# A change to a kernel

A Trainium2 kernel in Tile for eight cores. Each change is traced through the code before it is run; then its result is given, and at the end why.

## The inputs

From the reference program:

~~~python
kernel_name = 'mk_decoder_postln_d1_seqx_r4_5c9d6a'
~~~

The reference program's inputs, by name, type and shape, before any split over the cores:

~~~text
x: bfloat16 [16, 256, 256]
ctx_1024: bfloat16 [16, 77, 256]
L0_attn_W_qkv: bfloat16 [256, 768]
L0_attn_W_out: bfloat16 [256, 256]
L0_xattn_Wq: bfloat16 [256, 256]
L0_xattn_bq: bfloat16 [256]
L0_xattn_Wk: bfloat16 [256, 256]
L0_xattn_bk: bfloat16 [256]
L0_xattn_Wv: bfloat16 [256, 256]
L0_xattn_bv: bfloat16 [256]
L0_xattn_Wo: bfloat16 [256, 256]
L0_xattn_bo: bfloat16 [256]
L0_ffn_router_w: bfloat16 [256, 14]
L0_ffn_w1: bfloat16 [14, 256, 512]
L0_ffn_b1: bfloat16 [14, 512]
L0_ffn_w2: bfloat16 [14, 512, 256]
L0_ffn_b2: bfloat16 [14, 256]
~~~

## The kernel

This version passes the check below.

~~~python
import numpy as np
import ml_dtypes
from concourse import mybir, bass
from concourse.libnrt import (
    logical_to_physical_core_id,
    PhysicalAddress,
    get_dma_mask_from_physical,
)
F32 = mybir.dt.float32
BF = mybir.dt.bfloat16
I16 = mybir.dt.int16
I32 = mybir.dt.int32
U32 = mybir.dt.uint32
A = mybir.AluOpType
AF = mybir.ActivationFunctionType
X = mybir.AxisListType.X
NE = 14
BLK = 64
NS = NE * BLK
ND = 7
NSLOT = NS + BLK * ND
def input_shard_spec():
    c = ("core_a", "core_b", "hbm")
    return {"x": (c, None, None), "ctx_1024": (c, None, None)}
def _consts():
    p = np.arange(128)
    keys = [t for t in range(128) if t % 2 == (t // 16) % 2]
    parts = {
        "ident": np.eye(128),
        "sel": p[:, None] == np.array(keys)[None, :],
        "mk8": np.repeat(p[:, None] // 16 == np.arange(8)[None, :], 64, axis=1),
        "tri": (p[:, None] < p[None, :]),
        "mv8": np.repeat(p[:, None] // 13 == np.arange(8)[None, :], 17, axis=1),
        "h2": p[:, None] // 64 == np.arange(2)[None, :],
    }
    off, cols, arrs = {}, 0, []
    for k, v in parts.items():
        v = np.asarray(v, np.float32)
        off[k] = (cols, v.shape[1])
        cols += v.shape[1]
        arrs.append(v)
    blob = np.concatenate(arrs, axis=1).astype(ml_dtypes.bfloat16)
    r = np.arange(16)
    rows = np.concatenate([
        np.where(r[:, None] == np.arange(1024)[None, :] // 64, -1.0, 0.0),
        np.where(r[:, None] == np.arange(208)[None, :] // 13, -1.0, 0.0),
        np.repeat(r[:, None] == np.arange(NE)[None, :], BLK, axis=1),
    ], axis=1).astype(ml_dtypes.bfloat16)
    f = np.zeros((128, 64), np.float32)
    f[:, 0:14] = np.arange(14)[None, :]
    f[:, 14:21] = 64 * np.arange(1, 8)[None, :]
    f[:, 21:28] = np.arange(7)[None, :]
    f[:, 42] = 1e-5
    f[:, 43] = p
    for j in range(11):
        f[:, 44 + j] = p + 128 * j
    it = np.broadcast_to(np.arange(NSLOT, dtype=np.int16)[None, :], (128, NSLOT))
    return off, blob, rows, f, np.ascontiguousarray(it)
def kernel(tc, ins, outs):
    nc = tc.nc
    out = outs[0]
    PE, V, S, G = nc.tensor, nc.vector, nc.scalar, nc.gpsimd
    off, blob, rows, fconst, iot = _consts()
    d_blob = nc.inline_tensor(blob, name="cblob")
    d_rows = nc.inline_tensor(rows, name="crows")
    d_f = nc.inline_tensor(fconst, name="cf32")
    d_it = nc.inline_tensor(iot, name="ciota")
    with (
        tc.tile_pool(name="sb", bufs=1) as sb,
        tc.tile_pool(name="wk", bufs=4) as wk,
        tc.tile_pool(name="sm", bufs=8) as sm,
        tc.tile_pool(name="ps", bufs=8, space=bass.MemoryType.PSUM) as ps,
    ):
        sa_cm = tc.tile_pool(name="sa", bufs=1)
        sa = sa_cm.__enter__()
        def bank(dt=F32):
            return ps.tile([128, 512 if dt == F32 else 1024], dt, tag="b", name="bank")
        x_sb = sa.tile([128, 4, 256], BF, name="x_sb")
        wqkv = sa.tile([128, 2, 768], BF, name="wqkv")
        cb = sb.tile([128, blob.shape[1]], BF, name="cb")
        rowc = sb.tile([128, rows.shape[1]], BF, name="rowc")
        cf = sb.tile([128, 64], F32, name="cf")
        ctx = sa.tile([128, 2, 256], BF, name="ctx")
        wout = sa.tile([128, 2, 256], BF, name="wout")
        wx = sa.tile([128, 4, 2, 256], BF, name="wx")
        brow = sa.tile([128, 256], BF, name="brow")
        rw = sb.tile([128, 2, 14], BF, name="rw")
        b1 = sb.tile([128, 512], BF, name="b1")
        b2 = sb.tile([128, 256], BF, name="b2")
        it = sb.tile([128, NSLOT], I16, name="it")
        w1 = sb.tile([128, NE, 2, 512], BF, name="w1")
        w2 = sb.tile([128, NE, 4, 256], BF, name="w2")
        wd1 = sb.tile([128, ND, 2, 512], BF, name="wd1")
        wd2 = sb.tile([128, ND, 4, 256], BF, name="wd2")
        ones = sb.tile([128, 128], BF, name="ones")
        VB = sa.tile([128, 4, 8, 2, 17], BF, name="VB")
        CVA = sa.tile([128, 2, 8, 2, 17], BF, name="CVA")
        CVB = sa.tile([128, 2, 2, 8, 17], BF, name="CVB")
        mxs = sa.tile([128, 4, 128], BF, name="mxs")
        mxc = sa.tile([128, 4, 128], BF, name="mxc")
        nc.sync.dma_start(x_sb[:], ins["x"].rearrange("b (s p) d -> p (b s) d", p=128))
        nc.scalar.dma_start(cb[:], d_blob[:, :])
        nc.sync.dma_start(wqkv[:], ins["L0_attn_W_qkv"].rearrange("(c p) f -> p c f", p=128))
        S.preload_act_table_set("natural_log_exp_and_others")
        V.memset(rowc[:], 0.0)
        V.memset(mxs[:], 0.0)
        V.memset(VB[:], 0.0)
        V.memset(ones[:], 1.0)
        G.memset(brow[:], 0.0)
        G.memset(mxc[:], 0.0)
        G.memset(CVA[:], 0.0)
        G.memset(b1[:], 0.0)
        G.memset(b2[:], 0.0)
        nc.sync.dma_start(rowc[0:16], d_rows[:, :])
        nc.sync.dma_start(cf[:], d_f[:, :])
        nc.sync.dma_start(ctx[0:77], ins["ctx_1024"].rearrange("b s d -> s b d"))
        for i, n in ((1, "Wk"), (2, "Wv"), (0, "Wq"), (3, "Wo")):
            if i == 3:
                nc.sync.dma_start(wout[:], ins["L0_attn_W_out"].rearrange("(c p) f -> p c f", p=128))
            nc.sync.dma_start(wx[:, i], ins["L0_xattn_" + n].rearrange("(c p) f -> p c f", p=128))
        for i, n in enumerate(("bq", "bk", "bv", "bo")):
            nc.sync.dma_start(brow[i:i + 1], ins["L0_xattn_" + n][:].unsqueeze(0))
        nc.sync.dma_start(rw[:], ins["L0_ffn_router_w"].rearrange("(c p) f -> p c f", p=128))
        nc.sync.dma_start(it[:], d_it[:, :])
        nc.sync.dma_start(b1[0:14], ins["L0_ffn_b1"][:, :])
        nc.sync.dma_start(b2[0:14], ins["L0_ffn_b2"][:, :])
        for g in range(2):
            es = slice(g * 7, g * 7 + 7)
            nc.sync.dma_start(w1[:, es], ins["L0_ffn_w1"][es].rearrange("e (c p) f -> p e c f", p=128))
            nc.sync.dma_start(w2[:, es], ins["L0_ffn_w2"][es].rearrange("e (c p) f -> p e c f", p=128))
        def C(k):
            o, n = off[k]
            return cb[:, o:o + n]
        ident, tri, sel = C("ident"), C("tri"), C("sel")
        mk8 = C("mk8").rearrange("p (h k) -> p h k", h=8)
        selA, selB, ind = rowc[:, 0:1024], rowc[:, 1024:1232], rowc[:, 1232:1232 + NS]
        iota14, thr, iota7, zeros14 = cf[:, 0:14], cf[:, 14:21], cf[:, 21:28], cf[:, 28:42]
        eps, pidx = cf[:, 42:43], cf[:, 43:44]
        xT = sa.tile([128, 2, 512], BF, name="xT")
        xkT = sa.tile([128, 2, 4, 64], BF, name="xkT")
        qT = sa.tile([128, 2, 512], BF, name="qT")
        kT = sa.tile([128, 2, 4, 64], BF, name="kT")
        KB = sa.tile([128, 2, 4, 8, 64], BF, name="KB")
        ctxT = sa.tile([128, 2, 2, 77], BF, name="ctxT")
        ctxB = sa.tile([128, 2, 2, 8, 13], BF, name="ctxB")
        wxT = sa.tile([128, 4, 2, 256], BF, name="wxT")
        bT = sa.tile([128, 2, 4], F32, name="bT")
        ckT = sa.tile([128, 2, 2, 77], BF, name="ckT")
        CKA = sa.tile([128, 2, 2, 8, 64], BF, name="CKA")
        CKB = sa.tile([128, 2, 2, 8, 13], BF, name="CKB")
        x1 = sa.tile([128, 4, 256], BF, name="x1")
        x1T = sa.tile([128, 2, 512], BF, name="x1T")
        cqT = sa.tile([128, 2, 512], BF, name="cqT")
        x2 = sb.tile([128, 4, 256], BF, name="x2")
        x2T = sb.tile([128, 2, 512], BF, name="x2T")
        xk_ps = bank()
        for t in range(4):
            for c in range(2):
                PE.matmul(xk_ps[:, c * 256 + t * 64:c * 256 + (t + 1) * 64], x_sb[:, t, c * 128:(c + 1) * 128], sel,
                          start=True, stop=True)
        V.tensor_copy(xkT[:].rearrange("p c s k -> p (c s k)"), xk_ps[:])
        xp = bank(BF)
        for c in range(2):
            for t in range(4):
                PE.transpose(xp[:, c * 512 + t * 128:c * 512 + (t + 1) * 128], x_sb[:, t, c * 128:(c + 1) * 128], ident)
            S.copy(xT[:, c, :], xp[:, c * 512:(c + 1) * 512])
        k_ps = bank()
        for m in range(2):
            for c in range(2):
                PE.matmul(k_ps[:, m * 256:(m + 1) * 256], wqkv[:, c, 256 + m * 128:256 + (m + 1) * 128],
                          xkT[:, c].rearrange("p s k -> p (s k)"), start=c == 0, stop=c == 1)
        V.tensor_copy(kT[:].rearrange("p m s k -> p (m s k)"), k_ps[:])
        for m in range(2):
            q_ps = bank()
            for c in range(2):
                PE.matmul(q_ps[:], wqkv[:, c, m * 128:(m + 1) * 128], xT[:, c, :], start=c == 0, stop=c == 1)
            S.copy(qT[:, m, :], q_ps[:])
        for s in range(4):
            V.tensor_tensor(KB[:, :, s], kT[:, :, s].unsqueeze(2).to_broadcast([128, 2, 8, 64]),
                            mk8.unsqueeze(1).to_broadcast([128, 2, 8, 64]), A.mult)
        v_ps = bank()
        for s in range(4):
            for w in range(2):
                for c in range(2):
                    PE.matmul(v_ps[w * 64:(w + 1) * 64, s * 128:(s + 1) * 128], xkT[:, c, s, :],
                              wqkv[:, c, 512:768].rearrange("p (r h d) -> p r h d", h=2, d=16)[:, :, w, :],
                              start=c == 0, stop=c == 1)
        for w in range(2):
            pr = slice(w * 64, (w + 1) * 64)
            for s in range(4):
                (S.copy if w else V.tensor_copy)(
                    VB[pr, s, :, w, 0:16], v_ps[pr, s * 128:(s + 1) * 128].rearrange("p (r d) -> p r d", d=16))
            V.memset(VB[pr, :, :, w, 16], 1.0)
            G.memset(CVA[pr, :, :, w, 16], 1.0)
        def cross_prep():
            cp = bank(BF)
            for b in range(2):
                for c in range(2):
                    PE.transpose(cp[:, (c * 2 + b) * 78:(c * 2 + b) * 78 + 77], ctx[0:77, b, c * 128:(c + 1) * 128], ident[0:77, 0:77])
            for c in range(2):
                PE.transpose(cp[:, 512 + c * 128:512 + (c + 1) * 128], brow[:, c * 128:(c + 1) * 128], ident)
            S.copy(ctxT[:].rearrange("p c b k -> p (c b) k"), cp[:, 0:312].rearrange("p (g k) -> p g k", k=78)[:, :, 0:77])
            V.tensor_copy(bT[:], cp[:, 512:768].rearrange("p (c k) -> p c k", c=2)[:, :, 0:4])
            yield
            for c in range(2):
                V.tensor_copy(ctxB[:, c], ctxT[:, c, :, 64:77].unsqueeze(2).to_broadcast([128, 2, 8, 13]))
            for n, i in enumerate((1, 2, 0, 3)):
                wp = bank(BF)
                for c in range(2):
                    for e in range(2):
                        PE.transpose(wp[:, c * 256 + e * 128:c * 256 + (e + 1) * 128], wx[:, i, e, c * 128:(c + 1) * 128], ident)
                S.copy(wxT[:, i].rearrange("p c e -> p (c e)"), wp[:, 0:512])
                if n == 0:
                    yield
                    ck_ps = bank()
                    for m in range(2):
                        for c in range(2):
                            PE.matmul(ck_ps[:, m * 154:(m + 1) * 154], wxT[:, 1, c, m * 128:(m + 1) * 128],
                                      ctxT[:, c].rearrange("p b k -> p (b k)"), start=c == 0, stop=c == 1)
                    for m in range(2):
                        V.tensor_scalar(ckT[:, m].rearrange("p b k -> p (b k)"), ck_ps[:, m * 154:(m + 1) * 154],
                                        bT[:, m, 1:2], None, A.add)
                    for m in range(2):
                        V.tensor_tensor(CKA[:, m], ckT[:, m, :, 0:64].unsqueeze(2).to_broadcast([128, 2, 8, 64]),
                                        mk8.unsqueeze(1).to_broadcast([128, 2, 8, 64]), A.mult)
                        V.tensor_tensor(CKB[:, m], ckT[:, m, :, 64:77].unsqueeze(2).to_broadcast([128, 2, 8, 13]),
                                        mk8[:, :, 0:13].unsqueeze(1).to_broadcast([128, 2, 8, 13]), A.mult)
                if n == 1:
                    yield
                    v_ps = bank()
                    for b in range(2):
                        for w in range(2):
                            o = v_ps[w * 64:(w + 1) * 64, b * 128:(b + 1) * 128]
                            vw = lambda a: a.rearrange("p (r h d) -> p r h d", h=2, d=16)[:, :, w, :]
                            for c in range(2):
                                PE.matmul(o, ctxT[:, c, b, 0:64], vw(wxT[:, 2, c, :]), start=c == 0, stop=False)
                            PE.matmul(o, ind[:, 128:192], vw(brow[:]), start=False, stop=True)
                    for b in range(2):
                        for w in range(2):
                            pr = slice(w * 64, (w + 1) * 64)
                            (S.copy if w else V.tensor_copy)(
                                CVA[pr, b, :, w, 0:16], v_ps[pr, b * 128:(b + 1) * 128].rearrange("p (r d) -> p r d", d=16))
                    v_ps = bank()
                    for b in range(2):
                        o = v_ps[0:104, b * 256:(b + 1) * 256]
                        for c in range(2):
                            PE.matmul(o, ctxB[:, c, b].rearrange("p w k -> p (w k)"), wxT[:, 2, c, :], start=c == 0, stop=False)
                        PE.matmul(o, ind[:, 128:129].to_broadcast([128, 104]), brow[:], start=False, stop=True)
                        V.tensor_tensor(CVB[0:104, b, :, :, 0:16], o.rearrange("p (r h d) -> p r h d", h=8, d=16),
                                        mv8[:, :, 0:16].unsqueeze(1).to_broadcast([104, 2, 8, 16]), A.mult)
                        V.tensor_copy(CVB[0:104, b, :, :, 16], mv8[:, :, 16].unsqueeze(1).to_broadcast([104, 2, 8]))
                yield
        def layernorm(src, dst, act):
            st = sm.tile([128, 6], F32, name="st")
            mv = sm.tile([128, 2], F32, name="mv")
            ve = sm.tile([128, 1], F32, name="ve")
            rs = sm.tile([128, 1], F32, name="rs")
            V.bn_stats(st[:], src)
            V.bn_aggr(mv[:], st[:])
            S.activation(ve[:], mv[:, 1:2], AF.Ln, bias=eps)
            S.activation(rs[:], ve[:], AF.Exp, scale=-0.5)
            if act:
                ng = sm.tile([128, 1], F32, name="ng")
                nb = sm.tile([128, 1], F32, name="nb")
                V.tensor_scalar(ng[:], mv[:, 0:1], -1.0, None, A.mult)
                S.activation(nb[:], rs[:], AF.Copy, scale=ng[:])
                S.activation(dst, src, AF.Identity, bias=nb[:], scale=rs[:])
            else:
                V.tensor_scalar(dst, src, mv[:, 0:1], rs[:], A.subtract, A.mult)
        def transpose2(src, dst):
            tp = bank(BF)
            for c in range(2):
                PE.transpose(tp[:, c * 128:(c + 1) * 128], src[:, c * 128:(c + 1) * 128], ident)
            S.copy(dst, tp[:, 0:256].rearrange("p (c t) -> p c t", c=2))
        def max_rows(mx):
            mt_ps = bank(BF)
            PE.transpose(mt_ps[:, 0:128], mx, ident)
            mt = sm.tile([128, 128], BF, name="mt")
            S.copy(mt[:], mt_ps[:, 0:128])
            return mt
        def attn_out(o_ps):
            ov = o_ps[:, 0:272].rearrange("p (h d) -> p h d", d=17)
            rc = sm.tile([128, 16], F32, name="rc")
            V.reciprocal(rc[:], ov[:, :, 16])
            y = wk.tile([128, 256], BF, name="y")
            V.tensor_tensor(y[:].rearrange("p (h d) -> p h d", d=16), ov[:, :, 0:16],
                            rc[:].unsqueeze(2).to_broadcast([128, 16, 16]), A.mult)
            return y
        def project(yT, res, wo, bias):
            z = bank()
            PE.matmul(z[:, 0:256], ident, res, start=True, stop=False)
            if bias:
                PE.matmul(z[:, 0:256], ind[:, 192:193].to_broadcast([128, 128]), brow[:], start=False, stop=False)
            for c in range(2):
                PE.matmul(z[:, 0:256], yT[:, c, :], wo(c), start=False, stop=c == 1)
            return z
        oh = sb.tile([128, 4, 14], BF, name="oh")
        ohT = sb.tile([14, 4, 128], BF, name="ohT")
        idx = sb.tile([128, 4, 8], U32, name="idx")
        a64 = sb.tile([128, 4], F32, name="a64")
        rk = sb.tile([128, 4], F32, name="rk")
        sumexp = sb.tile([128, 4], F32, name="sumexp")
        wgt = sb.tile([128, 4], F32, name="wgt")
        Sst = sb.tile([128, 4, NS], BF, name="Sst")
        Sov = sb.tile([128, 4, 64 * ND], BF, name="Sov")
        mv8 = C("mv8")[0:104].rearrange("p (h d) -> p h d", h=8)
        last_exp = [None]
        def after(inst, prev):
            tc.add_manual_dep(
                inst.ins, prev.ins.name,
                mybir.DependencyInfo(mybir.DependencyClass.NoSync, mybir.DependencyReason.DATA),
                reason="table load order")
        def tile_steps(t):
            b = t // 2
            tok = slice(t * 128, (t + 1) * 128)
            for m in range(2):
                s_ps = bank()
                PE.matmul(s_ps[:], qT[:, m, tok], KB[:, m, t].rearrange("p h k -> p (h k)"), start=True, stop=True)
                V.tensor_reduce(mxs[:, t, m * 8:(m + 1) * 8], s_ps[:].rearrange("p (h k) -> p h k", k=64), X, A.max)
            yield
            mt = max_rows(mxs[:, t, :])
            yield
            P = wk.tile([128, 10, 128], BF, name="P")
            for m in range(2):
                t_ps = bank()
                for r in range(4):
                    o = t_ps[:, r * 128:(r + 1) * 128]
                    h0 = m * 8 + 2 * r
                    PE.matmul(o, KB[:, m, t, 2 * r:2 * r + 2, :].rearrange("p h k -> p (h k)"), qT[:, m, tok], start=True, stop=False)
                    PE.matmul(o, selA[:, h0 * 64:(h0 + 2) * 64], mt[:], start=False, stop=True)
                S.activation(P[:, m * 4:(m + 1) * 4, :].rearrange("p r q -> p (r q)"), t_ps[:], AF.Exp, scale=0.25)
            yield
            o_ps = bank()
            for r in range(8):
                PE.matmul(o_ps[:, r * 34:(r + 1) * 34], P[:, r, :], VB[:, t, r].rearrange("p h d -> p (h d)"), start=True, stop=True)
            y = attn_out(o_ps)
            yield
            yT = wk.tile([128, 2, 128], BF, name="yT")
            transpose2(y, yT[:])
            yield
            z = project(yT, x_sb[:, t, :], lambda c: wout[:, c, :], False)
            layernorm(z[:, 0:256], x1[:, t, :], False)
            yield
            transpose2(x1[:, t, :], x1T[:, :, tok])
            yield
            cq_ps = bank()
            for m in range(2):
                o = cq_ps[:, m * 128:(m + 1) * 128]
                for c in range(2):
                    PE.matmul(o, wxT[:, 0, c, m * 128:(m + 1) * 128], x1T[:, c, tok], start=c == 0, stop=c == 1)
            for m in range(2):
                S.activation(cqT[:, m, tok], cq_ps[:, m * 128:(m + 1) * 128], AF.Identity, bias=bT[:, m, 0:1])
            yield
            mxb = sm.tile([128, 16], BF, name="cmxb")
            sb_ps = bank()
            for m in range(2):
                s_ps = bank()
                PE.matmul(s_ps[:], cqT[:, m, tok], CKA[:, m, b].rearrange("p h k -> p (h k)"), start=True, stop=True)
                PE.matmul(sb_ps[:, m * 104:(m + 1) * 104], cqT[:, m, tok], CKB[:, m, b].rearrange("p h k -> p (h k)"), start=True, stop=True)
                V.tensor_reduce(mxc[:, t, m * 8:(m + 1) * 8], s_ps[:].rearrange("p (h k) -> p h k", k=64), X, A.max)
            V.tensor_reduce(mxb[:], sb_ps[:, 0:208].rearrange("p (h k) -> p h k", k=13), X, A.max)
            V.tensor_tensor(mxc[:, t, 0:16], mxc[:, t, 0:16], mxb[:], A.max)
            yield
            mt = max_rows(mxc[:, t, :])
            yield
            P = wk.tile([128, 10, 128], BF, name="P")
            for m in range(2):
                t_ps = bank()
                for r in range(4):
                    o = t_ps[:, r * 128:(r + 1) * 128]
                    h0 = m * 8 + 2 * r
                    PE.matmul(o, CKA[:, m, b, 2 * r:2 * r + 2, :].rearrange("p h k -> p (h k)"), cqT[:, m, tok], start=True, stop=False)
                    PE.matmul(o, selA[:, h0 * 64:(h0 + 2) * 64], mt[:], start=False, stop=True)
                S.activation(P[:, m * 4:(m + 1) * 4, :].rearrange("p r q -> p (r q)"), t_ps[:], AF.Exp, scale=0.25)
            t_ps = bank()
            for m in range(2):
                o = t_ps[0:104, m * 128:(m + 1) * 128]
                PE.matmul(o, CKB[:, m, b].rearrange("p h k -> p (h k)"), cqT[:, m, tok], start=True, stop=False)
                PE.matmul(o, selB[:, m * 104:(m + 1) * 104], mt[:], start=False, stop=True)
            S.activation(P[0:104, 8:10, :].rearrange("p r q -> p (r q)"), t_ps[0:104, 0:256], AF.Exp, scale=0.25)
            yield
            o_ps = bank()
            for m in range(2):
                PE.matmul(o_ps[:, m * 136:(m + 1) * 136], P[0:104, 8 + m, :], CVB[0:104, b, m].rearrange("p h d -> p (h d)"), start=True, stop=False, skip_group_check=True)
                for r in range(4 * m, 4 * m + 4):
                    PE.matmul(o_ps[:, r * 34:(r + 1) * 34], P[:, r, :], CVA[:, b, r].rearrange("p h d -> p (h d)"), start=False, stop=r == 4 * m + 3, skip_group_check=True)
            y = attn_out(o_ps)
            yield
            yT = wk.tile([128, 2, 128], BF, name="yT")
            transpose2(y, yT[:])
            yield
            z = project(yT, x1[:, t, :], lambda c: wxT[:, 3, c, :], True)
            layernorm(z[:, 0:256], x2[:, t, :], True)
            yield
            transpose2(x2[:, t, :], x2T[:, :, tok])
            yield
            lg_ps = bank()
            for c in range(2):
                PE.matmul(lg_ps[:, 0:14], x2T[:, c, tok], rw[:, c, :], start=c == 0, stop=c == 1)
            lg = lg_ps[:, 0:14]
            m8 = sm.tile([128, 8], F32, name="m8")
            nm = sm.tile([128, 1], F32, name="nm")
            V.max(m8[:], lg)
            V.max_index(idx[:, t, :], m8[:], lg)
            V.tensor_scalar(oh[:, t, :], iota14, idx[:, t, 0:1], None, A.is_equal)
            V.tensor_scalar(nm[:], m8[:, 0:1], -1.0, None, A.mult)
            V.tensor_scalar(a64[:, t:t + 1], idx[:, t, 0:1], 64.0, None, A.mult)
            ex = sm.tile([128, 14], F32, name="ex")
            last_exp[0] = S.activation(ex[:], lg, AF.Exp, bias=nm[:], accum_out=sumexp[:, t:t + 1])
            yield
            rk_ps = bank()
            for j in range(t):
                PE.matmul(rk_ps[:, 0:14], ones[:], oh[:, j, :], start=j == 0, stop=False)
            PE.matmul(rk_ps[:, 0:14], tri, oh[:, t, :], start=t == 0, stop=True)
            rj = sm.tile([128, 14], F32, name="rj")
            V.scalar_tensor_tensor(rj[:], rk_ps[:, 0:14], 1.0, oh[:, t, :], A.mult, A.mult, accum_out=rk[:, t:t + 1])
            fl = sm.tile([128, 1], F32, name="fl")
            V.tensor_scalar(fl[:], rk[:, t:t + 1], float(BLK), 4096.0, A.is_ge, A.mult)
            sl = sm.tile([128, 1], F32, name="sl")
            V.scalar_tensor_tensor(sl[:], rk[:, t:t + 1], a64[:, t:t + 1], fl[:], A.add, A.add)
            V.tensor_scalar(Sst[:, t, :], it[:, 0:NS], sl[:], None, A.is_equal)
            yield
        OFFS = (0, 0, 2, 2)
        live = [(-1, 0, cross_prep())] + [(OFFS[t], t, tile_steps(t)) for t in range(4)]
        step = 0
        while live:
            nxt = []
            for s0, t, g in live:
                if step >= s0 and next(g, 0) == 0:
                    continue
                nxt.append((s0, t, g))
            live = nxt
            step += 1
        V.reciprocal(wgt[:], sumexp[:])
        gelu_load = S.preload_act_table(AF.Gelu)
        after(gelu_load, last_exp[0])
        cnt_ps = bank()
        for j in range(4):
            PE.matmul(cnt_ps[:, 0:14], ones[:], oh[:, j, :], start=j == 0, stop=j == 3)
        cnt = sm.tile([128, 14], F32, name="cnt")
        V.tensor_copy(cnt[:], cnt_ps[:, 0:14])
        cmp = sm.tile([128, 14, 7], F32, name="cmp")
        V.tensor_tensor(cmp[:], cnt[:].unsqueeze(2).to_broadcast([128, 14, 7]), thr.unsqueeze(1).to_broadcast([128, 14, 7]), A.is_gt)
        ov = sm.tile([128, 14], F32, name="ov")
        V.tensor_reduce(ov[:], cmp[:], X, A.add)
        inc = sm.tile([128, 14], F32, name="inc")
        V.tensor_tensor_scan(inc[:], ov[:], zeros14, 0.0, A.add, A.add)
        exc = sm.tile([128, 14], F32, name="exc")
        V.tensor_tensor(exc[:], inc[:], ov[:], A.subtract)
        cmp2 = sm.tile([128, 7, 14], F32, name="cmp2")
        V.tensor_tensor(cmp2[:], inc[:].unsqueeze(1).to_broadcast([128, 7, 14]), iota7.unsqueeze(2).to_broadcast([128, 7, 14]), A.is_le)
        bef = sm.tile([128, 7], F32, name="bef")
        V.tensor_reduce(bef[:], cmp2[:], X, A.add)
        be = sm.tile([128, 7], F32, name="be")
        V.tensor_scalar(be[:], bef[:], 13.0, None, A.min)
        bei = sm.tile([128, 7], I32, name="bei")
        V.tensor_copy(bei[:], be[:])
        for j in range(ND):
            v = nc.sync.value_load(bei[0:1, j:j + 1], min_val=0, max_val=NE - 1)
            nc.sync.dma_start(wd1[:, j], ins["L0_ffn_w1"][bass.ds(v, 1)].rearrange("e (c p) f -> p (e c) f", p=128))
            nc.sync.dma_start(wd2[:, j], ins["L0_ffn_w2"][bass.ds(v, 1)].rearrange("e (c p) f -> p (e c) f", p=128))
        t1 = sm.tile([128, 4, 14], F32, name="t1")
        V.tensor_tensor(t1[:], oh[:], exc[:].unsqueeze(1).to_broadcast([128, 4, 14]), A.mult)
        ob = sm.tile([128, 4], F32, name="ob")
        V.tensor_reduce(ob[:], t1[:], X, A.add)
        ob2 = sm.tile([128, 4], F32, name="ob2")
        V.tensor_scalar(ob2[:], ob[:], 64.0, float(NS - BLK), A.mult, A.add)
        dl = sm.tile([128, 4], F32, name="dl")
        V.tensor_tensor(dl[:], ob2[:], a64[:], A.subtract)
        gd = sm.tile([128, 4], F32, name="gd")
        V.scalar_tensor_tensor(gd[:], rk[:], float(BLK), dl[:], A.is_ge, A.mult)
        s1 = sm.tile([128, 4], F32, name="s1")
        V.tensor_tensor(s1[:], rk[:], a64[:], A.add)
        slot = sm.tile([128, 4], F32, name="slot")
        V.tensor_tensor(slot[:], s1[:], gd[:], A.add)
        for t in range(4):
            V.tensor_scalar(Sov[:, t, :], it[:, NS:NSLOT], slot[:, t:t + 1], None, A.is_equal)
        ind2 = sb.tile([128, ND, 64], BF, name="ind2")
        V.tensor_scalar(ind2[:], be[:].unsqueeze(2).to_broadcast([128, ND, 64]), pidx, None, A.is_equal)
        sa_cm.__exit__(None, None, None)
        mo_cm = tc.tile_pool(name="mo", bufs=1, reuse_waits="tile")
        mo = mo_cm.__enter__()
        identf = sb.tile([128, 128], F32, name="identf")
        G.tensor_copy(identf[:], ident)
        STs = mo.tile([128, 11, 512], BF, name="STs")
        XS = mo.tile([128, 2, 3, 448], BF, name="XS")
        hid = mo.tile([128, 4, 3, 448], BF, name="hid")
        Ys = mo.tile([128, 11, 256], BF, name="Ys")
        G.memset(Ys[64:128, 10, :], 0.0)
        def dispatch(g):
            for c in range(2):
                g_ps = bank()
                for t in range(4):
                    rhs = Sst[:, t, g * 448:(g + 1) * 448] if g < 2 else Sov[:, t, :]
                    PE.matmul(g_ps[:, 0:448], x2[:, t, c * 128:(c + 1) * 128], rhs, start=t == 0, stop=t == 3)
                (V.tensor_copy if c else S.copy)(XS[:, c, g, :], g_ps[:, 0:448])
        def up(g):
            for f in range(4):
                h_ps = bank()
                rhs = ind[:, g * 448:(g + 1) * 448] if g < 2 else ind2[:].rearrange("e j s -> e (j s)")
                PE.matmul(h_ps[:, 0:448], b1[:, f * 128:(f + 1) * 128], rhs, start=True, stop=False, skip_group_check=True)
                for j in range(7):
                    for c in range(2):
                        lw = (w1[:, g * 7 + j] if g < 2 else wd1[:, j])[:, c, f * 128:(f + 1) * 128]
                        PE.matmul(h_ps[:, j * 64:(j + 1) * 64], lw, XS[:, c, g, j * 64:(j + 1) * 64],
                                  start=False, stop=(j == 6 and c == 1), skip_group_check=True)
                last_exp[0] = S.activation(hid[:, f, g, :], h_ps[:, 0:448], AF.Gelu)
        def down(qs):
            y_ps = [bank() for _ in range(2)]
            for n, q in enumerate(qs):
                for f in range(4):
                    for k in range(2):
                        e = 2 * q + k
                        if e == 21:
                            continue
                        gg, j = divmod(e, 7)
                        PE.matmul(y_ps[k][k * 64:(k + 1) * 64, n * 256:(n + 1) * 256], hid[:, f, gg, j * 64:(j + 1) * 64],
                                  w2[:, e, f, :] if gg < 2 else wd2[:, j, f, :], start=f == 0, stop=f == 3)
            for k in range(2):
                n = len(qs) - (qs[-1] == 10 and k == 1)
                (V.tensor_copy if k else S.copy)(
                    Ys[k * 64:(k + 1) * 64, qs[0]:qs[0] + n, :].rearrange("p n d -> p (n d)"),
                    y_ps[k][k * 64:(k + 1) * 64, 0:256 * n])
        dispatch(0)
        dispatch(1)
        up(0)
        sr_ps = bank()
        for t in range(4):
            PE.matmul(sr_ps[:, t * 128:(t + 1) * 128], slot[:, t:t + 1].to_broadcast([128, 128]), identf[:], start=True, stop=True)
        sr = mo.tile([128, 512], I16, name="sr")
        V.tensor_copy(sr[:], sr_ps[:])
        oT_ps = bank(BF)
        for t in range(4):
            PE.transpose(oT_ps[0:14, t * 128:(t + 1) * 128], oh[:, t, :], ident)
        S.copy(ohT[:].rearrange("e t q -> e (t q)"), oT_ps[0:14, 0:512])
        dispatch(2)
        up(1)
        for j in range(11):
            V.tensor_scalar(STs[:, j, :], sr[:], cf[:, 44 + j:45 + j], None, A.is_equal)
        for qs in ((0, 1), (2, 3), (4, 5), (6,)):
            down(qs)
        up(2)
        exp_load = S.preload_act_table_set("natural_log_exp_and_others")
        after(exp_load, last_exp[0])
        for qs in ((7, 8), (9, 10)):
            down(qs)
        evry = mo.tile([128, 8, 4, 256], BF, name="evry")
        fin = sb.tile([128, 4, 256], BF, name="fin")
        ov_ = out.rearrange("b (s p) d -> p (b s) d", p=128)
        ov8 = out.rearrange("(r b) (s p) d -> p r (b s) d", p=128, r=8)
        with tc.collective(replica_groups=[list(range(8))], shared_outs=[evry[:]], sems=4) as cc:
            for t in range(4):
                tok = slice(t * 128, (t + 1) * 128)
                c_ps = bank()
                PE.matmul(c_ps[:, 0:256], ohT[:, t, :], b2[0:14], start=True, stop=False)
                for j in range(11):
                    PE.matmul(c_ps[:, 0:256], STs[:, j, tok], Ys[:, j, :], start=False, stop=j == 10)
                z = wk.tile([128, 256], F32, name="z")
                V.scalar_tensor_tensor(z[:], c_ps[:, 0:256], wgt[:, t:t + 1], x2[:, t, :], A.mult, A.add)
                layernorm(z[:], fin[:, t, :], t % 2 == 1)
                for arm in tc.SwitchCoreId([mybir.EngineType.Pool, mybir.EngineType.SP], n=128):
                    r = arm.logical % 8
                    phys = logical_to_physical_core_id(arm.logical - r, arm.node_id_4, trn_type="TRN2")
                    pa = PhysicalAddress.from_phys(phys, node_id=arm.node_id_4)
                    if r:
                        cc.remote_dma(evry[:, r, t], fin[:, t, :], remote_sem=cc.sems[t],
                                      dma_engine_mask=get_dma_mask_from_physical(int(arm) % 128, phys),
                                      pid=pa.pnc, routing_id=pa.rid)
                    else:
                        cc.wait_entry_barrier(synchronizes=[evry[:, :, t]])
                        n = 0
                        for r2 in range(1, 8):
                            p2 = logical_to_physical_core_id(arm.logical + r2, arm.node_id_4, trn_type="TRN2")
                            n += bin(get_dma_mask_from_physical(p2, phys)).count("1")
                        cc.wait_inc(cc.sems[t], n, acquire=[evry[:, :, t]])
                        nc.sync.dma_start(ov8[:, 1:8, t, :], evry[:, 1:8, t, :])
                        nc.sync.dma_start(ov_[:, t, :], fin[:, t, :])
        mo_cm.__exit__(None, None, None)
~~~

## The check

Each version is built for the chip and then run in the instruction-level simulator with its race detector on. The run must end, and the outputs must be finite and agree with the reference within bounds. A version can fail by a data race, a semaphore race, a deadlock, NaN or inf, wrong values, a read of memory that it has not written, or a refusal by the build. The simulator fills memory that was never written with NaN and refuses most reads of bytes that still belong to an earlier tile. Tile gives a tile its slot at its first write; tiles of one tag take their slots in the order in which the code first writes them, while other ready work may be reordered; a deadlock over slots is found when the kernel is built.

## Change 1, to the kernel above

~~~diff
--- before.py
+++ after.py
@@ -420,7 +420,7 @@
             V.scalar_tensor_tensor(sl[:], rk[:, t:t + 1], a64[:, t:t + 1], fl[:], A.add, A.add)
             V.tensor_scalar(Sst[:, t, :], it[:, 0:NS], sl[:], None, A.is_equal)
             yield
-        OFFS = (0, 0, 2, 2)
+        OFFS = (0, 2, 0, 2)
         live = [(-1, 0, cross_prep())] + [(OFFS[t], t, tile_steps(t)) for t in range(4)]
         step = 0
         while live:
~~~

### Trace

1. There is one hunk. `OFFS = (0, 0, 2, 2)` becomes `OFFS = (0, 2, 0, 2)`. It moves the starting trip of the generators for tiles 1 and 2. No shape, tag, bank count or semaphore line changes. What moves is the program order of every instruction in `tile_steps(1)` and `tile_steps(2)`, including accesses to the shared tiles `oh`, `rk`, `a64`, `sumexp`, `Sst`, `x1`, `x2`, and allocations under tag "b" and the `sm`/`wk` tags.

2. The driver: `if step >= s0 and next(g, 0) == 0: continue`. A yield returns None, so the generator stays; exhaustion returns 0 and removes it. Each live generator advances one segment per trip, in list order cross, 0, 1, 2, 3. With the new offsets, tiles 0 and 2 run segment k at step k-1, and tiles 1 and 3 run it at step k+1.

3. Segments of `tile_steps`, split at yields: 1 scores/max, 2 `max_rows`, 3 first exp, 4 `attn_out`, 5 `yT`, 6 first layernorm, 7 `x1T`, 8 `cqT`, 9 cross max, 10 `max_rows`, 11 second exp, 12 second `attn_out`, 13 `yT`, 14 second layernorm, 15 `x2T`, 16 logits and `oh`, 17 rank and `Sst`.
   - Tiles 0 and 2: segment 16 at step 15, segment 17 at step 16.
   - Tiles 1 and 3: segment 16 at step 17, segment 17 at step 18.

4. Does the earlier start of tile 2 outrun `cross_prep`? Tile 2 first reads `wxT[:, 0]` in segment 8, at step 7. `cross_prep` starts at step 0 as well, since step begins at 0 even though its offset is -1. Its loop order 1, 2, 0, 3 has these segments: first transposes; `ctxB` plus the n=0 transposes; key work; n=1 transposes; value work; n=2; n=3. The n=2 segment is the sixth, at step 5, and n=3 is at step 6. Step 7 is later, and tile 0 needs the same trip. The cross inputs are written first.

5. Inputs to the first segments: `qT`, `KB`, `VB` for all four s are written before the loop. `mxs` and `mxc` are memset whole. Tile 2 has `b = 1`, and `CKA`, `CKB`, `CVA`, `CVB` are built for both b by step 4, ahead of segment 9 at step 8. These reads have writers.

6. Is there any read that crosses tiles? Segment 17 has one: `for j in range(t): PE.matmul(rk_ps[:, 0:14], ones[:], oh[:, j, :], ...)`.
   - t=0 reads `oh[:, 0]`, written step 15; the read is at step 16.
   - t=2 at step 16 reads `oh[:, 0]` (step 15), `oh[:, 1]`, then `oh[:, 2]` (step 15).
   - `oh[:, 1, :]` is written only by `V.tensor_scalar(oh[:, t, :], iota14, idx[:, t, 0:1], None, A.is_equal)` of tile 1, at step 17.
   - t=1 at step 18 reads 0 and 1; t=3 at step 18 reads 0, 1, 2, 3. All are written by step 17.

7. Could something else fill `oh[:, 1, :]`, or could the dependency tracker reverse the pair? `oh` comes from `sb` with bufs=1 and has no memset; its only writes are the four one-hot lines. The read is issued before the write, so tracking makes it a write-after-read: tile 1's write must wait for tile 2's matmul. Reordering cannot repair it. The tile already has its slot from the write at step 15, so this is no missing-slot refusal, and the pair is ordered, so no race.

8. Following the value: the 14 columns of `oh[:, 1]` still hold the NaN fill. `ones` contracts over partitions, so `rk_ps[:, 0:14]` becomes NaN in every partition. `V.scalar_tensor_tensor(rj[:], ...)` multiplies by `oh[:, 2, :]`; NaN times 0 remains NaN, and `accum_out=rk[:, 2:3]` is NaN. Then `sl` is NaN, and later `slot[:, 2]`; `sr_ps` takes NaN too. The equality tests could turn it into zeros, so the final output might be finite, but the NaN has appeared on the way.

9. Remaining: `last_exp[0]` is last set by tile 3 at step 17, after tile 1 in list order, so the Gelu preload edge still follows all exps. Each segment uses its "b" banks locally; every trip pairs the same two phases as before with tile numbers exchanged, so slot pressure is unchanged.

10. Forecast: the certain fault on every schedule is the rank matmul of tile 2 taking `oh[:, 1, :]` before its writer. Described at its source it is an unwritten read; since unwritten bytes are filled with NaN rather than refused, it is expected to show as NaN in the rank chain.

Verdict before the run: it produces NaN or inf (chance of passing: 2 in 100).

### Result

The version read memory that it had not written, or went out of bounds.

~~~text
concourse.bass_interp.WorkerFailure: Worker process crashed during simulation: 1 (exit code 1), 2 (exit code 1), 3 (exit code 1), 4 (exit code 1), 5 (exit code 1), 6 (exit code 1), 7 (exit code 1), 8 (exit code 1)
Worker 1 raised RuntimeError: Attempt to read data for sbuf tensor oh_250 (id: 46) accessed memory that's uninitialized
(The other workers' errors are in this exception's `raised`, and on stderr.)
~~~

## Trying a fix

Step 6 of the trace found it: the message's uninitialized `oh_250` is tile `oh`, whose `oh[:, 1]` tile 2's rank matmul reads early. Ranks need only be a permutation of 0 to count minus one within an expert, so the sum should follow writing order 0, 2, 1, 3, which keeps the new offsets.

~~~diff
--- before.py
+++ after.py
@@ -410,5 +410,5 @@
             yield
             rk_ps = bank()
-            for j in range(t):
+            for j in ((), (0, 2), (0,), (0, 2, 1))[t]:
                 PE.matmul(rk_ps[:, 0:14], ones[:], oh[:, j, :], start=j == 0, stop=False)
             PE.matmul(rk_ps[:, 0:14], tri, oh[:, t, :], start=t == 0, stop=True)
~~~

Tile 2 now sums only `oh[:, 0]` and its own rows, tile 1 sums 0 and 2, and tile 3 sums all, each written at an earlier step. Every nonempty list begins with 0, so `start=j == 0` still opens the group. Ranks within an expert stay a permutation of 0 to count minus one, so slots remain distinct and overflow totals hold. The remaining risk is a slot deadlock in the new interleaving, which looks small. Chance of passing: 92 in 100.

The patched version passed the check.

The pass confirms that each rank sum now reads only slices of `oh` with an earlier writer, and it bears out that no slot deadlock arises in the new interleaving; the patched version was not run on a chip. The patch cures the fault and keeps `OFFS = (0, 2, 0, 2)`. It gives up only the rank order by tile index. The literal tuples are tied to these offsets, so another change to `OFFS` may need new ones.

## Why change 1 failed

Each slice of `oh` must be written before its first read; the rule comes from the code and the message. Before the change, `(0, 0, 2, 2)` wrote slice 1 at step 15 and ranked tile 2 at step 18.

A chip would likely be harmed (not run): tile 2's rank would use whatever bytes SBUF holds. Even zeros there let tokens of tiles 1 and 2 with one expert share a slot.

The trace in hindsight. The trace had the cause right, but not the kind of failure: NaN was forecast and the simulator refused the read. Step 6 decided it.

Step 10 is false in "filled with NaN rather than refused": the read was refused. Step 8 is false in "the NaN has appeared on the way": the run stopped at a read of `oh`, so its chain was never computed. Step 9's "with tile numbers exchanged" holds for which phases share a trip but leaves out their order within it: phases formerly ran as tiles 0, 1, then 2, 3, and now alternate over 0, 1, 2, 3. That step therefore did not show its claim about slot pressure. The failing version did reach simulation, so no deadlock over slots was found at build, and the patched version passed with the same interleaving.

To carry over. When a change reorders interleaved generators, list each slice that one generator reads from another, here between tiles `oh[:, j, :]` for every j below t, and compare the writer's and reader's step numbers and, within one step, their order in the list. If a slice that a plain matmul reads, as here, has no earlier writer, expect this simulator to refuse the read rather than pass NaN on.
